# Interleaving the row-maximum units of the first two head pairs, reordering the K/Q placements to match, and a longer, shrinking lead of the maximum pass over the exponential pass

A Trainium2 kernel in raw Bass, reviewed for correctness before it was run.

## The reference

~~~python
import numpy as np
import jax
import jax.numpy as jnp
def _softmax(x, axis=-1):
    return jax.nn.softmax(x, axis=axis)
def _gelu(x):
    return jax.nn.gelu(x, approximate=True)
def _silu(x):
    return jax.nn.silu(x)
def _sigmoid(x):
    return jax.nn.sigmoid(x)
def _layernorm(x, axis=-1, eps=1e-05):
    m = jnp.mean(x, axis=axis, keepdims=True)
    v = jnp.var(x, axis=axis, keepdims=True)
    return (x - m) / jnp.sqrt(v + eps)
def _scatter_add(tgt, idx, src, axis=0):
    return tgt.at[idx].add(src)
def _segment_sum(src, seg, n):
    return jax.ops.segment_sum(src, seg, n)
kernel_name = 'mk_macaron_d1_jaxref_r8_e3f896'
def setup_inputs(seed: int=0):
    np.random.seed(seed)
    _w = jnp.asarray
    def _L0_attn_setup():
        import jax, jax.numpy as jnp
        import numpy as np
        B, S, HID = (2, 256, 128)
        NH = 16
        HD = HID // NH
        BASE = 10000.0
        def rotate_half(x):
            x1, x2 = jnp.split(x, 2, axis=-1)
            return jnp.concatenate((-x2, x1), axis=-1)
        key = jax.random.key(seed)
        ks = jax.random.split(key, 9)
        sc = 1.0 / np.sqrt(HID)
        inp = {'x': jax.random.normal(ks[0], (B, S, HID), dtype=jnp.float32), 'wq': jax.random.normal(ks[1], (HID, HID), dtype=jnp.float32) * sc, 'bq': jnp.zeros((HID,), dtype=jnp.float32), 'wk': jax.random.normal(ks[2], (HID, HID), dtype=jnp.float32) * sc, 'bk': jnp.zeros((HID,), dtype=jnp.float32), 'wv': jax.random.normal(ks[3], (HID, HID), dtype=jnp.float32) * sc, 'bv': jnp.zeros((HID,), dtype=jnp.float32), 'wo': jax.random.normal(ks[4], (HID, HID), dtype=jnp.float32) * sc, 'bo': jnp.zeros((HID,), dtype=jnp.float32)}
        return inp
    _L0_attn_in = _L0_attn_setup()
    def _L0_ffn_setup():
        import jax, jax.numpy as jnp
        import numpy as np
        EPS = 1e-06
        LN_EPS = 1e-05
        def _absmean_core(W):
            gamma = jnp.mean(jnp.abs(W)) + EPS
            Ws = W / gamma
            Wq = jnp.sign(Ws) * jnp.minimum(jnp.round(jnp.abs(Ws)), 1.0)
            return (Wq, gamma)
        @jax.custom_vjp
        def absmean(W):
            return _absmean_core(W)[0]
        def _absmean_fwd(W):
            Wq, gamma = _absmean_core(W)
            return (Wq, gamma)
        def _absmean_bwd(gamma, g):
            return (g / gamma,)
        absmean.defvjp(_absmean_fwd, _absmean_bwd)
        def layernorm(x, w, b, eps=LN_EPS):
            mu = jnp.mean(x, axis=-1, keepdims=True)
            var = jnp.mean((x - mu) ** 2, axis=-1, keepdims=True)
            return (x - mu) * jax.lax.rsqrt(var + eps) * w + b
        key = jax.random.key(seed)
        k1, k2, k3 = jax.random.split(key, 3)
        d, h = (128, 512)
        B, T = (8, 256)
        return {'x': jax.random.normal(k1, (B, T, d), jnp.float32), 'W_fc': jax.random.normal(k2, (h, d), jnp.float32), 'ln_w': jnp.ones((h,), jnp.float32), 'ln_b': jnp.zeros((h,), jnp.float32), 'W_proj': jax.random.normal(k3, (d, h), jnp.float32)}
    _L0_ffn_in = _L0_ffn_setup()
    _d = {'L0_attn_x': _L0_attn_in['x'], 'L0_attn_wq': _L0_attn_in['wq'], 'L0_attn_bq': _L0_attn_in['bq'], 'L0_attn_wk': _L0_attn_in['wk'], 'L0_attn_bk': _L0_attn_in['bk'], 'L0_attn_wv': _L0_attn_in['wv'], 'L0_attn_bv': _L0_attn_in['bv'], 'L0_attn_wo': _L0_attn_in['wo'], 'L0_attn_bo': _L0_attn_in['bo'], 'L0_ffn_W_fc': _L0_ffn_in['W_fc'], 'L0_ffn_ln_w': _L0_ffn_in['ln_w'], 'L0_ffn_ln_b': _L0_ffn_in['ln_b'], 'L0_ffn_W_proj': _L0_ffn_in['W_proj']}
    _x0 = _d['L0_attn_x']
    _d['L0_attn_x'] = jax.random.normal(jax.random.fold_in(jax.random.key(seed), 1), (1, 2048, 128), dtype=_x0.dtype)
    del _x0
    return _d
def reference(L0_attn_x, L0_attn_wq, L0_attn_bq, L0_attn_wk, L0_attn_bk, L0_attn_wv, L0_attn_bv, L0_attn_wo, L0_attn_bo, L0_ffn_W_fc, L0_ffn_ln_w, L0_ffn_ln_b, L0_ffn_W_proj):
    def _L0_attn_ref(x, wq, bq, wk, bk, wv, bv, wo, bo):
        import jax, jax.numpy as jnp
        import numpy as np
        B, S, HID = (2, 256, 128)
        NH = 16
        HD = HID // NH
        BASE = 10000.0
        def rotate_half(x):
            x1, x2 = jnp.split(x, 2, axis=-1)
            return jnp.concatenate((-x2, x1), axis=-1)
        b, s, _ = x.shape
        def proj(w, bias):
            return (x @ w.T + bias).reshape(b, s, NH, HD).transpose(0, 2, 1, 3)
        q = proj(wq, bq)
        k = proj(wk, bk)
        v = proj(wv, bv)
        inv_freq = 1.0 / BASE ** (jnp.arange(0, HD, 2, dtype=jnp.float32) / HD)
        t = jnp.arange(s, dtype=jnp.float32)
        freqs = jnp.einsum('i,j->ij', t, inv_freq)
        emb = jnp.concatenate((freqs, freqs), axis=-1)
        cos = jnp.cos(emb)[None, None]
        sin = jnp.sin(emb)[None, None]
        q = q * cos + rotate_half(q) * sin
        k = k * cos + rotate_half(k) * sin
        scores = jnp.einsum('bhqd,bhkd->bhqk', q, k) / np.sqrt(HD).astype(np.float32)
        attn = jax.nn.softmax(scores, axis=-1)
        out = jnp.einsum('bhqk,bhkd->bhqd', attn, v)
        out = out.transpose(0, 2, 1, 3).reshape(b, s, HID)
        return out @ wo.T + bo
    def _L0_ffn_ref(x, W_fc, ln_w, ln_b, W_proj):
        import jax, jax.numpy as jnp
        import numpy as np
        EPS = 1e-06
        LN_EPS = 1e-05
        def _absmean_core(W):
            gamma = jnp.mean(jnp.abs(W)) + EPS
            Ws = W / gamma
            Wq = jnp.sign(Ws) * jnp.minimum(jnp.round(jnp.abs(Ws)), 1.0)
            return (Wq, gamma)
        @jax.custom_vjp
        def absmean(W):
            return _absmean_core(W)[0]
        def _absmean_fwd(W):
            Wq, gamma = _absmean_core(W)
            return (Wq, gamma)
        def _absmean_bwd(gamma, g):
            return (g / gamma,)
        absmean.defvjp(_absmean_fwd, _absmean_bwd)
        def layernorm(x, w, b, eps=LN_EPS):
            mu = jnp.mean(x, axis=-1, keepdims=True)
            var = jnp.mean((x - mu) ** 2, axis=-1, keepdims=True)
            return (x - mu) * jax.lax.rsqrt(var + eps) * w + b
        h = jnp.einsum('btd,hd->bth', x, absmean(W_fc))
        h = jax.nn.gelu(h, approximate=False)
        h = layernorm(h, ln_w, ln_b)
        return jnp.einsum('bth,dh->btd', h, absmean(W_proj))
    x = L0_attn_x
    x = x + 0.5 * _L0_ffn_ref(_layernorm(x, axis=-1), L0_ffn_W_fc, L0_ffn_ln_w, L0_ffn_ln_b, L0_ffn_W_proj)
    x = x + _L0_attn_ref(_layernorm(x, axis=-1), L0_attn_wq, L0_attn_bq, L0_attn_wk, L0_attn_bk, L0_attn_wv, L0_attn_bv, L0_attn_wo, L0_attn_bo)
    x = x + 0.5 * _L0_ffn_ref(_layernorm(x, axis=-1), L0_ffn_W_fc, L0_ffn_ln_w, L0_ffn_ln_b, L0_ffn_W_proj)
    return x
_drawn_inputs = setup_inputs
def setup_inputs(seed=0):
    import zlib
    import numpy as np
    out = dict(_drawn_inputs(seed))
    spreads = {'L0_attn_bq': (0.0, 0.8),
     'L0_attn_bk': (0.0, 0.8),
     'L0_attn_bv': (0.0, 0.8),
     'L0_attn_bo': (0.0, 0.8),
     'L0_ffn_ln_w': (1.0, 0.2),
     'L0_ffn_ln_b': (0.0, 0.1)}
    factors = {'L0_attn_wq': 8.0, 'L0_attn_wk': 8.0, 'L0_attn_wv': 3.562, 'L0_attn_wo': 3.195}
    for name, (base, spread) in spreads.items():
        noise = np.random.default_rng([zlib.crc32(name.encode()), seed]).standard_normal(out[name].shape)
        drawn = base * np.exp(spread * noise) if base else spread * noise
        out[name] = jnp.asarray(drawn.astype(out[name].dtype))
    for name, factor in factors.items():
        out[name] = (out[name] * factor).astype(out[name].dtype)
    return out
~~~

## The kernel before

This version passed the check below.

Parts that the change does not touch are left out, as marked.

~~~python
from contextlib import ExitStack
import numpy as np
import concourse.bass as bass
from concourse import mybir
F32 = mybir.dt.float32
BF16 = mybir.dt.bfloat16
ALU = mybir.AluOpType
ACT = mybir.ActivationFunctionType
AX = mybir.AxisListType
P = 128
S = 2048
D = 128
H = 512
NH = 16
HD = D // NH
NT = S // P
CT = 4
NC = NT // CT
CS = CT * P
KH = H // P
LN_EPS = 1e-5
ABS_EPS = 1e-6
Q_PART = (0, 1, 0, 1, 2, 0)
K_PART = (0, 1, 1, 0, 0, 2)
HR = 64
R_QK = len(Q_PART) * HD
R_ALL = R_QK + 3
PAIRS = NH // 2
SCALE = float(1.0 / np.sqrt(np.float32(HD)))
VW = 2 * HD
VCOLS = NH * VW + 32 - VW
A_STEP = CT * NC
B_STEP = 2 * NT
QH = CS // 2
PV_LAG = 2
LEAD = 25
PRING = 16
NG = NC * PAIRS
UNITS = NG * A_STEP
TOP_AT = 1
CUT_AT = 3
REC_AT = 6
OUT_AT = 2
ROW_DMAS = 4
OD_DMAS = 4
WIDE_FROM = (2 * (UNITS - LEAD) + 3) // 4 * 4
WIDE = 5
WIDE_OUT_AT = 6
LATE = {(NG - 2, 19): ("O", 0), (NG - 2, 23): ("O", 1), (NG - 2, 31): ("O", 2),
        (NG - 1, 11): ("F", 0), (NG - 1, 15): ("F", 1), (NG - 1, 23): ("F", 2), (NG - 1, 27): ("H", 0)}
WARM = 7
W_DMAS = 9
QK_SEQ = ("K0", "Q0", "K1", "K2", "K3")
UNIT_SEQ = ("K0", "Q0", "K1", "Q1", "K2", "Q2", "K3", "Q3")
PLACE_SEQ = (("K0", 0), ("Q0", 0), ("K1", 0), ("K0", 1), ("Q0", 1), ("K2", 0), ("K1", 1), ("K3", 0), ("K2", 1), ("K3", 1))
UNIT_BANKS = 3
PARTS = 3
VB = 3
PLACE = 4
Q_STEPS = 3
Q_DMAS = len(Q_PART)
C_EXP = 3
C_ONE = 1
C_RING = PRING // 2
def rope_tables():
    inv = (1.0 / 10000.0 ** (np.arange(0, HD, 2, dtype=np.float32) / np.float32(HD))).astype(np.float32)
    ang = (np.arange(S, dtype=np.float32)[:, None] * inv[None, :]).astype(np.float32).astype(np.float64)
    cos = np.concatenate([np.cos(ang), np.cos(ang)], 1)
    sin = np.concatenate([-np.sin(ang), np.sin(ang)], 1)
    both = np.stack([cos, sin], 0).astype(np.float32)
    both = np.broadcast_to(both.reshape(2, S, 1, HD), (2, S, NH, HD)).reshape(2, S, P)
    return np.ascontiguousarray(both.transpose(2, 0, 1))
def macaron(nc, x, wq, bq, wk, bk, wv, bv, wo, bo, w_fc, ln_w, ln_b, w_proj, out):
    rope_dram = nc.inline_tensor(rope_tables(), name="rope_tables").ap()
    q_dram = nc.dram_tensor("q_bounce", [NC - 1, P, 3, CS], BF16, kind="Internal").ap()
    recip_dram = nc.dram_tensor("recip_bounce", [NC - 1, P, CS // HD], F32, kind="Internal").ap()
    with ExitStack() as ctx:
        def sb(name, shape, dt=F32):
            return ctx.enter_context(nc.sbuf_tensor(name, shape, dt))
        def sem(name):
            return ctx.enter_context(nc.semaphore(name))
        ps = ctx.enter_context(nc.psum_tensor("ps", [P, 8, 512], F32))
        psb = ps[:, :, :].bitcast(BF16)
        FC, TP = 0, 7
        PR = (4, 6)
        TB, MB, WB = 4, 5, 6
        A0, EXP, PO = 0, (4, 5, 7), 6
        X = sb("X", [P, NT, D])
        X1 = sb("X1", [P, NT, D])
        X2 = sb("X2", [P, NT, D])
        Y = X1
        XB = sb("XB", [P, NT, D])
        ring = sb("ring", [P, PRING, CS])
        hid = ring[:, 0:KH, :]
        sq = ring[:, KH:2 * KH, :]
        sqsum = ring[:, 2 * KH:2 * KH + 2, :]
        XT = ring[:, 2 * KH + 2:2 * KH + 4, :]
        xn = sb("xn", [P, 2, CT, D])
        st = sb("st", [P, NT, 6])
        mv = sb("mv", [P, NT, 2])
        ve = sb("ve", [P, NT])
        rs = sb("rs", [P, NT])
        mean2 = sb("mean2", [P, CT])
        msq4 = sb("msq4", [P, CT])
        var4 = sb("var4", [P, CT])
        rsh = sb("rsh", [P, CT])
        eps = sb("eps", [P, CT])
        half_neg = sb("half_neg", [P, CT])
        ident = sb("ident", [P, P])
        identb = sb("identb", [P, P], BF16)
        ones = sb("ones", [P, P])
        early = sb("early", [P, 8 * CS])
# ... lines 113 to 130 left out
        WT = sb("WT", [P, 2, D])
        WQK = sb("WQK", [P, 2, 2, D])
# ... lines 133 to 146 left out
        KT = sb("KT", [P, PAIRS, S], BF16)
        QT = sb("QT", [P, PAIRS, S], BF16)
        XF = QT[:, 0:2, :].rearrange("p j n -> p (j n)").bitcast(F32)
        OT = X[:, :, :].rearrange("p t d -> p (t d)")
        OD = rope[:, :, 0:2 * CS].rearrange("p k (c n) -> p c k n", c=2)
        xl = rope[:, :, 2 * CS:4 * CS].rearrange("p a (b t d) -> p a b t d", b=2, t=CT)
        Vx = sb("Vx", [P, NT, VCOLS])
        mh = sb("mh", [P, 2, 2, CT, NC])
        top = sb("top", [P, 2 * CT])
        cuts = sb("cuts", [P, 2, 2 * CT])
# ... lines 157 to 217 left out
        placed = sem("placed")
        place_ev = sem("place_ev")
        q_step = sem("q_step")
        q_out = sem("q_out")
        q_in = [[sem(f"q_in{h}_{c}") for c in range(1, NC)] for h in range(2)]
        m_in = [[sem(f"m_in{h}_{j}") for j in range(PAIRS)] for h in range(2)]
        a_ready = sem("a_ready")
        a_free = sem("a_free")
        b_ready = sem("b_ready")
        p_ready = sem("p_ready")
# ... lines 228 to 247 left out
        def sum_rows(h, kind, half, g):
            j, c = g % PAIRS, g // PAIRS
            r, to = 64 * h + 32 * half + HD * kind, 64 * h + HD * j
            if kind and c < NC - 1:
                n = HD // 2
                return (dense[to + n * half:to + n * (half + 1), c % 2, :],
# ... lines 254 to 258 left out
        def unit_wait(eng, u):
# ... lines 260 to 262 left out
            else:
                eng.wait_ge(unit_kept, u + 1 - sum(owners))
        def late_tiles(bank):
            return ps[:, bank, :].rearrange("p (t d) -> p t d", t=CT)
        def o_tiles(c):
            return late_tiles(A0 + c % 2 if c < NC - 1 else TP)
# ... lines 269 to 278 left out
        def _(sp):
# ... lines 280 to 294 left out
            def sums(g):
                sp.wait_ge(po_free, g + C_ONE + 1)
                if g >= 2 * PAIRS and g % PAIRS == 0:
                    sp.wait_ge(ot_ready, g // PAIRS - 1)
                for kind in range(2):
# ... lines 300 to 316 left out
            rows(0)
            for g in range(NG):
                if g:
                    sums(g - 1)
                if g + 1 < NG:
                    rows(g + 1)
                if g > PAIRS and g % PAIRS == 3:
                    spread(g // PAIRS - 1)
                c = g // Q_STEPS
                if 1 <= c < NC:
                    if g % Q_STEPS == 0:
                        q_bounce(c)
                    else:
                        q_scatter(c, Q_DMAS // 2 * (g % Q_STEPS - 1))
            sums(NG - 1)
            for c in range(NC):
                sp.wait_ge(y_ready, c + 1)
# ... lines 334 to 337 left out
        def _(pool):
# ... lines 339 to 394 left out
            def q_piece(c, piece):
# ... lines 396 to 398 left out
                if piece == 0:
                    pool.wait_ge(unit_kept, 2 * c)
                    g.tensor_tensor(a, a, cosine, ALU.mult).then_inc(q_step, 1)
                    g.tensor_tensor(b, b, sine, ALU.mult).then_inc(q_step, 1)
                elif piece == 1:
                    pool.wait_ge(q_step, done + 2)
                    if c > 1:
# ... lines 406 to 419 left out
            MSTEPS = 4
# ... lines 421 to 446 left out
            def sums(i):
                pool.wait_ge(po_free, i + C_ONE + 1)
                if i >= 2 * PAIRS and i % PAIRS == 0:
                    pool.wait_ge(ot_ready, i // PAIRS - 1)
                for kind in range(2):
# ... lines 452 to 461 left out
            rows(0)
            for i in range(NG):
                if i == NG - 1:
                    for c in range(NC - 1):
                        ln_scale(2, c, c)
                if i:
                    sums(i - 1)
                if i + 1 < NG:
                    cut_max(i + 1)
                    rows(i + 1)
                if i > PAIRS and i % PAIRS == 4:
                    divide(i // PAIRS - 1)
                c = i // Q_STEPS
                if c + 1 < NC:
                    q_piece(c + 1, i % Q_STEPS)
                if 1 <= c < NC and i % Q_STEPS:
                    q_scatter(c, Q_DMAS // 2 * (i % Q_STEPS - 1))
                if i < NC:
                    bias_rows(i)
            for c in range(NC - 1):
                residual(1, c)
            sums(NG - 1)
            ln_scale(2, NC - 1, NC - 1)
            hidden_scale(1, 0)
# ... lines 486 to 490 left out
        def _(dve):
# ... lines 492 to 512 left out
            def abs_rows(n):
                dve.wait_ge((wf_in, wp_in)[n], 16)
                v.tensor_reduce(asum[:, n:n + 1], natural[n], AX.X, ALU.add, apply_absolute_value=True)\
                    .then_inc(abs_sum, 1)
            def ternary(n):
# ... lines 518 to 560 left out
            def add_squares(n):
                for k in range(1, KH):
                    dve.wait_ge(s_ready, n * KH + k + 1)
                    if k == 1 and n >= 2:
                        dve.wait_ge(pr_ready, n - 1)
                    if k > 1:
# ... lines 567 to 574 left out
            def variance(n):
# ... lines 576 to 583 left out
                dve.drain()
                v.tensor_scalar(var4[:, :], var4[:, :], 4.0 * LN_EPS, None, ALU.max).then_inc(h_var, 1)
            def update(n):
                o = results(n % 2)
# ... lines 588 to 600 left out
            def turned_half(x, k):
                s, n, c = QK_SEQ.index(x), "QK".index(x[0]), int(x[1])
                u = 2 * UNIT_SEQ.index(x) + k
                dve.wait_ge(unit_ready, u + 1)
                if s >= 2:
# ... lines 606 to 608 left out
            def turned_sum(x):
                s = QK_SEQ.index(x)
                dve.wait_ge(unit_turned, 2 * s + 2)
                v.tensor_tensor(turn[:, s % 2, 0, :], turn[:, s % 2, 0, :], turn[:, s % 2, 1, :], ALU.add)\
                    .then_inc(whole, 1)
            def rest(x):
                s = QK_SEQ.index(x)
                dve.wait_ge(cut0, s + 1)
                v.tensor_tensor(turn[:, s % 2, 1, :], turn[:, s % 2, 0, :], parts[s % PARTS][:, 0, :], ALU.subtract)\
                    .then_inc(rest_ready, 1)
            def last_part(x):
                s = QK_SEQ.index(x)
                dve.wait_ge(cut1, s + 1)
                v.tensor_tensor(parts[s % PARTS][:, 2, :], turn[:, s % 2, 1, :], parts[s % PARTS][:, 1, :], ALU.subtract)\
                    .then_inc(cut2, 1)
            def values(c):
                dve.wait_ge(v_ready, c + 1)
                v.tensor_tensor(Vx[:, c * CT:(c + 1) * CT, 0:NH * VW].rearrange("p t (h n) -> p t h n", n=VW)[:, :, :, 0:HD],
                                ps[:, VB, :].rearrange("p (t h n) -> p t h n", t=CT, n=HD),
                                biasB[:, 2, :].rearrange("p (h n) -> p h n", n=HD).unsqueeze(1)
                                .broadcast_to([P, CT, NH, HD]), ALU.add).then_inc(v_free, 1)
            add_squares(0)
            variance(0)
            update(0)
            stats1(0)
            add_squares(1)
            norm1(0)
            variance(1)
            add_squares(2)
            update(1)
            stats1(1)
            norm1(1)
            variance(2)
            add_squares(3)
            update(2)
            stats1(2)
            dve.wait_ge(rope_in, 32)
            dve.wait_ge(v_set, 1)
            variance(3)
            turned_half("K0", 0)
            norm1(2)
            values(0)
            turned_half("K0", 1)
            turned_sum("K0")
            update(3)
            turned_half("Q0", 0)
            rest("K0")
            turned_half("Q0", 1)
            values(1)
            stats1(3)
            turned_sum("Q0")
            last_part("K0")
            turned_half("K1", 0)
            rest("Q0")
            turned_half("K1", 1)
            norm1(3)
            turned_sum("K1")
            last_part("Q0")
            values(2)
            turned_half("K2", 0)
            rest("K1")
            turned_half("K2", 1)
            turned_sum("K2")
            last_part("K1")
            turned_half("K3", 0)
            values(3)
            turned_half("K3", 1)
            turned_sum("K3")
            def row_max(n):
                u = n % A_STEP
                q, kb = u % CT, u // CT
                bank = A0 + 2 * (n % 2)
                dve.wait_ge(a_ready, n + 1)
                v.tensor_reduce(mh[:, n // A_STEP % 2, :, q, kb], ps[:, bank:bank + 2, :], AX.X, ALU.max)\
                    .then_inc(a_free, 1)
            def whole_max(i):
                dve.wait_ge(a_free, (i + 1) * A_STEP)
                if i:
                    dve.wait_ge(mp_ready, i)
                v.tensor_reduce(top[:, :], mh[:, i % 2, :, :, :].rearrange("p h q n -> p (h q) n"), AX.X, ALU.max)\
                    .then_inc(top_ready, 1)
            def max_rows(i):
                dve.wait_ge(mp_ready, i + 1)
                if i >= 2:
                    for h in range(2):
                        dve.wait_ge(m_in[h][(i - 2) % PAIRS], 16 * ROW_DMAS * ((i - 2) // PAIRS + 1))
                v.transpose(mrow[:, i % 2, :], mp[:, i % 2, :]).then_inc(rows_ready, 1)
            def reciprocals(c):
                for h in range(2):
                    for x in range(2):
                        dve.wait_ge(o_out[h][x], 16 * OD_DMAS * (c + 1) * PAIRS // 2)
                sums = dense[:, c % 2, :] if c < NC - 1 else OD[:, c % 2, 1, :]
                v.reciprocal(sums, sums).then_inc(od_rec, 1)
            for n in range(UNITS):
                row_max(n)
                if n == 1:
                    rest("K2")
                if n == 2:
                    last_part("K2")
                if n == 4:
                    rest("K3")
                if n == 5:
                    last_part("K3")
                g, u = n // A_STEP, n % A_STEP
                if g and u == TOP_AT - 1:
                    whole_max(g - 1)
                if g and u == CUT_AT - 1:
                    max_rows(g - 1)
                if g > PAIRS and g % PAIRS == 3 and u == REC_AT:
                    reciprocals(g // PAIRS - 1)
            whole_max(NG - 1)
            max_rows(NG - 1)
            def take(c):
                dve.wait_ge(turned, c + 1)
                v.tensor_copy(XF[:, c * CS:(c + 1) * CS].rearrange("p (t d) -> p t d", t=CT), f_tiles(c)).then_inc(taken, 1)
            def output_chunk(c):
                dve.wait_ge(o_ready, c + 1)
                v.tensor_tensor(chunk(X2, c), o_tiles(c), chunk(X2, c), ALU.add).then_inc(x2_ready, 1)
                dve.wait_ge(x2_ready, c + 1)
                row_stats(X2, c, c)
            dve.wait_ge(x2_bias, NC)
            for c in range(NC - 1):
                output_chunk(c)
            dve.wait_ge(b_ready, (NG - 4) * B_STEP)
            for c in range(NC - 1):
                norm_rows(2, X2, c, c)
                if c:
                    take(c - 1)
            take(NC - 2)
            reciprocals(NC - 1)
            dve.wait_ge(od_rec, NC)
            v.tensor_tensor(OT[:, (NC - 1) * CS:NC * CS], OD[:, (NC - 1) % 2, 0, :], OD[:, (NC - 1) % 2, 1, :],
                            ALU.mult).then_inc(ot_ready, 1)
            add_squares(NC)
            output_chunk(NC - 1)
            variance(NC)
            norm_rows(2, X2, NC - 1, NC - 1)
            update(NC)
            add_squares(NC + 1)
            take(NC - 1)
            variance(NC + 1)
            update(NC + 1)
            add_squares(NC + 2)
            variance(NC + 2)
            add_squares(NC + 3)
            update(NC + 2)
            variance(NC + 3)
            update(NC + 3)
        @block.scalar
        def _(act):
            a = nc.scalar
            act.dma_start(lnw[:, :], ln_w.rearrange("(k p) -> p k", p=P), allow_slow_non_contiguous=True)\
                .then_inc(fold_w_in, 16)
            act.dma_start(lnb[:, :], ln_b.rearrange("(k p) -> p k", p=P), allow_slow_non_contiguous=True)\
                .then_inc(w_in, 16)
            for n, w in enumerate((wq, wk, wv, wo)):
                act.dma_start(w_n[:, n, :], w).then_inc(w_in, 16)
            for n, b in enumerate((bq, bk, bv, bo)):
                act.dma_start(biasB[:, n, :], b.partition_broadcast(P)).then_inc(w_in, 16)
            act.wait_ge(consts, 1)
            a.activation(table[:, 0:1], half_neg[:, 0:1], ACT.Gelu)
            act.wait_ge(consts, 2)
            chosen = stacked[:, :].rearrange("p (a h d) -> p a h d", a=2, h=2)
            for n in range(2):
                for r in range(len(Q_PART)):
# ... lines 774 to 795 left out
            def gelu(n, k):
                act.wait_ge(fc_ready, n * KH + k + 1)
                if n and k == 0:
                    act.wait_ge(hid_used, n)
                if n:
                    act.wait_ge(s_ready, (n - 1) * KH + k + 1)
                a.activation(hid[:, k, :], ps[:, FC + k, :], ACT.Gelu).then_inc(h_ready, 1)
            def square(n, k):
                act.wait_ge(h_ready, n * KH + k + 1)
                if n and k == 0:
                    act.wait_ge(sq_ready, n)
                a.activation(sq[:, k, :], hid[:, k, :], ACT.Square).then_inc(s_ready, 1)
# ... lines 808 to 835 left out
            for n in range(2, NC):
                gelus(n)
                squares(n)
            def first_cut(x):
                s = QK_SEQ.index(x)
                act.wait_ge(whole, s + 1)
                if s >= PARTS:
                    act.wait_ge(placed, 2 * PLACE_SEQ.index((QK_SEQ[s - PARTS], 1)) + 2)
                a.copy(parts[s % PARTS][:, 0, :], turn[:, s % 2, 0, :]).then_inc(cut0, 1)
            def second_cut(x):
                s = QK_SEQ.index(x)
                act.wait_ge(rest_ready, s + 1)
                a.copy(parts[s % PARTS][:, 1, :], turn[:, s % 2, 1, :]).then_inc(cut1, 1)
            def keep(c, k):
                u = 2 * UNIT_SEQ.index(f"Q{c}") + k
                act.wait_ge(unit_ready, u + 1)
                act.wait_ge(WpC_ready, 2)
                a.activation(qraw[:, c - 1, k, :], ps[:, u % UNIT_BANKS, :], ACT.Identity, bias=biasT[:, 0, k:k + 1])\
                    .then_inc(unit_kept, 1)
            def put(x, par, half):
                c, first = int(x[1]), 4 * half + par
                act.wait_ge(placed, 2 * PLACE_SEQ.index((x, par)) + half + 1)
                at = ps[:, PLACE + 2 * half:PLACE + 2 * half + 2, :]
                if x[0] == "K":
                    a.activation(KT[:, first:first + 3:2, c * CS:(c + 1) * CS], at, ACT.Identity, bias=k_ones[:, 3:4])\
                        .then_inc(place_ev, 1)
                else:
                    a.copy(QT[:, first:first + 3:2, c * CS:(c + 1) * CS], at).then_inc(place_ev, 1)
            take_xt(4)
            take_xt(5)
            first_cut("K0")
            second_cut("K0")
            keep(1, 0)
            take_xt(6)
            first_cut("Q0")
            put("K0", 0, 0)
            second_cut("Q0")
            keep(1, 1)
            put("K0", 0, 1)
            first_cut("K1")
            keep(2, 0)
            put("Q0", 0, 0)
            take_xt(7)
            second_cut("K1")
            keep(2, 1)
            put("Q0", 0, 1)
            keep(3, 0)
            keep(3, 1)
            put("K1", 0, 0)
            put("K1", 0, 1)
            put("K0", 1, 0)
            put("K0", 1, 1)
            first_cut("K2")
            put("Q0", 1, 0)
            put("Q0", 1, 1)
            first_cut("K3")
            second_cut("K2")
            put("K2", 0, 0)
            put("K2", 0, 1)
            put("K1", 1, 0)
            put("K1", 1, 1)
            second_cut("K3")
            put("K3", 0, 0)
            put("K3", 0, 1)
            put("K2", 1, 0)
            put("K2", 1, 1)
            put("K3", 1, 0)
            put("K3", 1, 1)
            def exp_tile(g, k):
                n = g * B_STEP + k
                act.wait_ge(b_ready, n + 1)
                if k % 2 == 0:
                    act.wait_ge(pv_done, n // 2 + 1)
                a.activation(ring[:, n % PRING, :], ps[:, exp_bank(n), :], ACT.Exp, scale=SCALE).then_inc(p_ready, 1)
            def take_out(g):
                act.wait_ge(pv_done, (g + 1) * NT + C_RING)
                if g >= 2:
                    for h in range(2):
                        act.wait_ge(o_out[h][g % 2], 16 * OD_DMAS * (g // 2))
                a.copy(outT[:, g % 2, :], ps[:, PO, 0:QH]).then_inc(po_free, 1)
            for g in range(NG):
                for k in range(B_STEP):
                    exp_tile(g, k)
                    if g and k == (OUT_AT if g * B_STEP < WIDE_FROM else WIDE_OUT_AT):
                        take_out(g - 1)
            take_out(NG - 1)
            for n in range(NC, 2 * NC):
                gelus(n)
                squares(n)
        @block.tensor
        def _(pe):
            t = nc.tensor
            def put_xt(n):
                pe.wait_ge(xn_ready, n + 1)
                bank = TP if n < NC else VB
                if n:
                    pe.wait_ge(xt_ready, n)
                if n == NC:
                    pe.wait_ge(h_ready, NC * KH)
                elif n > NC:
                    pe.wait_ge(v_free, n - NC)
                for i in range(CT):
                    last = t.transpose(ps[:, bank, i * P:(i + 1) * P], xn[:, n % 2, i, :], ident[:, :])
                last.then_inc(xt_done, 1)
            def expand_block(n, k):
                c = n % NC
                if n:
                    pe.wait_ge(h_ready, (n - 1) * KH + k + 1)
                t.matmul(ps[:, FC + k, :], WfcT[:, k * P:(k + 1) * P], XF[:, c * CS:(c + 1) * CS],
                         start=True, stop=True).then_inc(fc_ready, 1)
            def expand(n):
                for k in range(KH):
                    expand_block(n, k)
            def warm(n, bank):
                for _ in range(n):
                    t.matmul(ps[:, bank, 0:H], identb[:, :], warm_in[:, :], start=True, stop=True)
            def sum_abs(n):
                pe.wait_ge(abs_sum, n + 1)
                t.matmul(ps[:, MB, n:n + 1], ones[:, :], asum[:, n:n + 1], start=True, stop=True).then_inc(abs_all, 1)
            def turn_ternary(n):
# ... lines 956 to 975 left out
            def out_tile(i, parity):
                bank = PR[parity] + i // 2
                return ps[:, bank, i % 2 * (D + 2):(i % 2 + 1) * (D + 2)]
            def contract(n):
                pe.wait_ge(h_ready, (n + 1) * KH)
# ... lines 981 to 1000 left out
            def unit(x, k):
                u, n, c = 2 * UNIT_SEQ.index(x) + k, "QK".index(x[0]), int(x[1])
                pe.wait_ge(xt_ready, NC + c + 1)
                if u >= UNIT_BANKS:
# ... lines 1005 to 1010 left out
            def value_rows(c):
# ... lines 1012 to 1014 left out
                last.then_inc(v_ready, 1)
            def place_half(x, par, half):
                s, n, at = QK_SEQ.index(x), "QK".index(x[0]), PLACE_SEQ.index((x, par))
                pe.wait_ge(cut2, s + 1)
                if at:
                    pe.wait_ge(place_ev, 2 * at + half - 1)
                else:
                    pe.wait_ge(x1_ready, NC)
# ... lines 1023 to 1026 left out
                last.then_inc(placed, 1)
            pe.wait_ge(consts, 1)
            sum_abs(0)
            warm(WARM, FC)
            turn_ternary(0)
            sum_abs(1)
            put_xt(0)
            pe.wait_ge(wfc_ready, 1)
            pe.wait_ge(xt_ready, 1)
            expand_block(0, 0)
            expand_block(0, 1)
            turn_ternary(1)
            expand_block(0, 2)
            expand_block(0, 3)
            other_weights()
            put_xt(1)
            pe.wait_ge(xt_ready, 2)
            expand(1)
            put_xt(2)
            contract(0)
            put_xt(3)
            sum_squares(0)
            contract(1)
            expand(2)
            sum_squares(1)
            contract(2)
            expand(3)
            sum_squares(2)
            contract(3)
            put_xt(4)
            sum_squares(3)
            units("K0")
            value_rows(0)
            units("Q0")
            put_xt(5)
            pe.wait_ge(xt_ready, NC + 2)
            value_rows(1)
            units("K1")
            unit("Q1", 0)
            put_xt(6)
            place_half("K0", 0, 0)
            unit("Q1", 1)
            place_half("K0", 0, 1)
            units("K2")
            value_rows(2)
            unit("Q2", 0)
            place_half("Q0", 0, 0)
            put_xt(7)
            unit("Q2", 1)
            place_half("Q0", 0, 1)
            units("K3")
            value_rows(3)
            units("Q3")
            for half in range(2):
                place_half("K1", 0, half)
            def max_mm(m):
                n, x = m // 2, m % 2
                g, u = n // A_STEP, n % A_STEP
                j, c = g % PAIRS, g // PAIRS
                h, q, kb = 1 - x, u % CT, u // CT
                rows = slice(HR * h, HR * h + R_QK)
                if x == 0:
                    if n >= 2:
                        pe.wait_ge(a_free, n - 1)
                    elif n == 0:
                        for last in range(2 * len(UNIT_SEQ) - UNIT_BANKS, 2 * len(UNIT_SEQ)):
                            unit_wait(pe, last)
                        pe.wait_ge(v_free, NC)
                    if g == 0 and q == 0:
                        pe.wait_ge(place_ev, 2 * max(PLACE_SEQ.index((y, 0)) for y in ("Q0", f"K{kb}")) + 1)
                    if g == 1 and u == 0:
                        pe.wait_ge(place_ev, 2 * len(PLACE_SEQ))
                    if c and j == 0 and u == 0:
                        for part in range(2):
                            pe.wait_ge(q_in[part][c - 1], 16 * Q_DMAS)
                at = c * CS + q * P
                mm = t.matmul(ps[:, A0 + 2 * (n % 2) + h, :], QT[rows, j, at:at + P],
                              KT[rows, j, kb * CS:(kb + 1) * CS], start=True, stop=True)
                if x:
                    mm.then_inc(a_ready, 1)
            def exp_mm(g, k):
                kt, h = k // 2, k % 2
                n, j, c = g * B_STEP + k, g % PAIRS, g // PAIRS
                rows = slice(HR * h, HR * h + R_ALL)
                if k == 0:
                    for x in range(2):
                        pe.wait_ge(m_in[x][j], (c + 1) * 16 * ROW_DMAS)
                if n >= WIDE_FROM + WIDE:
                    pe.wait_ge(p_ready, n - WIDE + 1 + C_EXP)
                elif n >= WIDE_FROM + C_EXP:
                    pe.wait_ge(a_free, UNITS)
                elif n >= C_EXP:
                    pe.wait_ge(p_ready, n + 1)
                t.matmul(ps[:, exp_bank(n), :], KT[rows, j, kt * P:(kt + 1) * P], QT[rows, j, c * CS:(c + 1) * CS],
                         start=True, stop=True).then_inc(b_ready, 1)
            def pv_tile(n):
                g, kt = n // NT, n % NT
                if kt == 0:
                    pe.wait_ge(po_free, g + C_ONE)
                pe.wait_ge(p_ready, 2 * (n + 1) + C_EXP)
                for h in range(2):
                    col = (2 * (g % PAIRS) + h) * VW
                    for half in range(2):
                        r = 64 * h + 32 * half
                        mm = t.matmul(ps[r:r + 32, PO, 0:QH], Vx[:, kt, col:col + 32],
                                      ring[:, (2 * n + h) % PRING, half * QH:(half + 1) * QH],
                                      start=(kt == 0), stop=(kt == NT - 1))
                mm.then_inc(pv_done, 1)
            def late(kind, c):
                if kind == "O":
                    pe.wait_ge(ot_ready, c + 1)
                    if c < NC - 1:
                        pe.wait_ge(a_free, UNITS)
                        if c >= 2:
                            pe.wait_ge(x2_ready, c - 1)
                    for i in range(CT):
                        at = c * CS + i * P
                        last = t.matmul(o_tiles(c)[:, i, :], OT[:, at:at + P], WT[:, 1, :], start=True, stop=True)
                    last.then_inc(o_ready, 1)
                elif kind == "H":
                    pe.wait_ge(taken, 2)
                    expand_block(NC, 0)
                else:
                    pe.wait_ge(xn_ready, c + 2 * NC + 1)
                    if c == NC - 1:
                        pe.wait_ge(h_ready, (c - 1 + NC) * KH + 2)
                    for i in range(CT):
                        last = t.transpose(f_tiles(c)[:, i, :], xl[:, c // 2, c % 2, i, :], ident[:, :])
                    last.then_inc(turned, 1)
            for n in range(LEAD):
                max_mm(2 * n)
                max_mm(2 * n + 1)
                if n == 1:
                    place_half("K0", 1, 0)
                    place_half("K0", 1, 1)
                if n == 2:
                    place_half("Q0", 1, 0)
                if n == 3:
                    place_half("Q0", 1, 1)
                if n == 5:
                    place_half("K2", 0, 0)
                    place_half("K2", 0, 1)
                if n == 6:
                    place_half("K1", 1, 0)
                if n == 7:
                    place_half("K1", 1, 1)
                if n == 9:
                    place_half("K3", 0, 0)
                    place_half("K3", 0, 1)
                if n == 10:
                    place_half("K2", 1, 0)
                if n == 11:
                    place_half("K2", 1, 1)
                if n == 12:
                    place_half("K3", 1, 0)
                if n == 13:
                    place_half("K3", 1, 1)
                if n > A_STEP:
                    warm(1, EXP[1])
            for g in range(NG):
                for k in range(B_STEP):
                    n = g * B_STEP + k
                    exp_mm(g, k)
                    if k % 2 and n + 2 * LEAD < 2 * UNITS:
                        max_mm(n - 1 + 2 * LEAD)
                        max_mm(n + 2 * LEAD)
                    if n < WIDE_FROM:
                        if k % 2 and n // 2 >= PV_LAG:
                            pv_tile(n // 2 - PV_LAG)
                    elif k % 4 == 1 and n > WIDE_FROM + 1:
                        pv_tile(n // 2 - PV_LAG - 2)
                        pv_tile(n // 2 - PV_LAG - 1)
                    if (g, k) in LATE:
                        late(*LATE[g, k])
            pv_tile(NG * NT - 4)
            pv_tile(NG * NT - 3)
            pe.wait_ge(taken, NC - 1)
            expand_block(NC, 1)
            pv_tile(NG * NT - 2)
            pv_tile(NG * NT - 1)
            pe.wait_ge(p_ready, NG * B_STEP + C_EXP)
            expand_block(NC, 2)
            expand_block(NC, 3)
            pe.wait_ge(po_free, NG + C_ONE)
            expand(NC + 1)
            contract(NC)
            late("O", NC - 1)
            sum_squares(NC)
            expand(NC + 2)
            pe.wait_ge(x2_ready, NC)
            contract(NC + 1)
            late("F", NC - 1)
            sum_squares(NC + 1)
            contract(NC + 2)
            pe.wait_ge(taken, NC)
            expand(NC + 3)
            sum_squares(NC + 2)
            contract(NC + 3)
            sum_squares(NC + 3)
_INS = ['L0_attn_x', 'L0_attn_wq', 'L0_attn_bq', 'L0_attn_wk', 'L0_attn_bk', 'L0_attn_wv', 'L0_attn_bv',
        'L0_attn_wo', 'L0_attn_bo', 'L0_ffn_W_fc', 'L0_ffn_ln_w', 'L0_ffn_ln_b', 'L0_ffn_W_proj']
_OUTS = [((1, S, D), 'float32')]
def kernel(**inputs):
    import numpy as _np
    import concourse.bacc as _bacc
    from concourse import mybir as _mybir
    from concourse.bass_utils import run_bass_kernel_spmd as _run
    nc = _bacc.Bacc("TRN2", target_bir_lowering=False, num_devices=1)
    arrays, args = {}, []
    for name in _INS:
        a = _np.ascontiguousarray(inputs[name])
        arrays[f"in_{name}_dram"] = a
        args.append(nc.dram_tensor(f"in_{name}_dram", a.shape, _mybir.dt.from_np(a.dtype), kind="ExternalInput").ap())
    for i, (shape, dtype) in enumerate(_OUTS):
        dt = _mybir.dt.from_np(_np.dtype(dtype))
        args.append(nc.dram_tensor(f"out_{i}_dram", shape, dt, kind="ExternalOutput").ap())
    macaron(nc, *args)
    r = _run(nc, [arrays], core_ids=[0])
    return r.results[0]["out_0_dram"]
~~~

## The change

The row-maximum pass runs ahead of the exponential pass on the tensor engine. At the start it stalls on K blocks that are not yet placed. The change takes the units of groups 0 and 1 in turns by K block, so that blocks already placed serve both groups, and moves the `K1` odd placement ahead of `K2` to match. The prelude grows from 25 to 34 units. The lead then falls back to 25, one unit every 28 steps, so the tail of the kernel keeps its old timing.

~~~diff
--- before.py
+++ after.py
@@ -32,9 +32,11 @@
 A_STEP = CT * NC
 B_STEP = 2 * NT
 QH = CS // 2
 PV_LAG = 2
+LEAD_FIRST = 34
 LEAD = 25
+LEAD_STEP = 28
 PRING = 16
 NG = NC * PAIRS
 UNITS = NG * A_STEP
 TOP_AT = 1
@@ -42,8 +44,12 @@
 REC_AT = 6
 OUT_AT = 2
 ROW_DMAS = 4
 OD_DMAS = 4
+TURNS = ((0, 0), (1, 0), (0, 1), (1, 1), (0, 2), (0, 3), (1, 2), (1, 3))
+ORDER = [(g, q, kb) for g, kb in TURNS for q in range(CT)]
+ORDER += [(g, u % CT, u // CT) for g in range(2, NG) for u in range(A_STEP)]
+LAST_OF = [max(n for n, (of, _, _) in enumerate(ORDER) if of == g) for g in range(NG)]
 WIDE_FROM = (2 * (UNITS - LEAD) + 3) // 4 * 4
 WIDE = 5
 WIDE_OUT_AT = 6
 LATE = {(NG - 2, 19): ("O", 0), (NG - 2, 23): ("O", 1), (NG - 2, 31): ("O", 2),
@@ -51,9 +57,9 @@
 WARM = 7
 W_DMAS = 9
 QK_SEQ = ("K0", "Q0", "K1", "K2", "K3")
 UNIT_SEQ = ("K0", "Q0", "K1", "Q1", "K2", "Q2", "K3", "Q3")
-PLACE_SEQ = (("K0", 0), ("Q0", 0), ("K1", 0), ("K0", 1), ("Q0", 1), ("K2", 0), ("K1", 1), ("K3", 0), ("K2", 1), ("K3", 1))
+PLACE_SEQ = (("K0", 0), ("Q0", 0), ("K1", 0), ("K0", 1), ("Q0", 1), ("K1", 1), ("K2", 0), ("K3", 0), ("K2", 1), ("K3", 1))
 UNIT_BANKS = 3
 PARTS = 3
 VB = 3
 PLACE = 4
@@ -674,16 +680,15 @@
             values(3)
             turned_half("K3", 1)
             turned_sum("K3")
             def row_max(n):
-                u = n % A_STEP
-                q, kb = u % CT, u // CT
+                g, q, kb = ORDER[n]
                 bank = A0 + 2 * (n % 2)
                 dve.wait_ge(a_ready, n + 1)
-                v.tensor_reduce(mh[:, n // A_STEP % 2, :, q, kb], ps[:, bank:bank + 2, :], AX.X, ALU.max)\
+                v.tensor_reduce(mh[:, g % 2, :, q, kb], ps[:, bank:bank + 2, :], AX.X, ALU.max)\
                     .then_inc(a_free, 1)
             def whole_max(i):
-                dve.wait_ge(a_free, (i + 1) * A_STEP)
+                dve.wait_ge(a_free, LAST_OF[i] + 1)
                 if i:
                     dve.wait_ge(mp_ready, i)
                 v.tensor_reduce(top[:, :], mh[:, i % 2, :, :, :].rearrange("p h q n -> p (h q) n"), AX.X, ALU.max)\
                     .then_inc(top_ready, 1)
@@ -708,13 +713,13 @@
                 if n == 4:
                     rest("K3")
                 if n == 5:
                     last_part("K3")
+                if n - TOP_AT in LAST_OF:
+                    whole_max(LAST_OF.index(n - TOP_AT))
+                if n - CUT_AT in LAST_OF:
+                    max_rows(LAST_OF.index(n - CUT_AT))
                 g, u = n // A_STEP, n % A_STEP
-                if g and u == TOP_AT - 1:
-                    whole_max(g - 1)
-                if g and u == CUT_AT - 1:
-                    max_rows(g - 1)
                 if g > PAIRS and g % PAIRS == 3 and u == REC_AT:
                     reciprocals(g // PAIRS - 1)
             whole_max(NG - 1)
             max_rows(NG - 1)
@@ -889,13 +894,13 @@
             put("Q0", 1, 0)
             put("Q0", 1, 1)
             first_cut("K3")
             second_cut("K2")
-            put("K2", 0, 0)
-            put("K2", 0, 1)
             put("K1", 1, 0)
             put("K1", 1, 1)
             second_cut("K3")
+            put("K2", 0, 0)
+            put("K2", 0, 1)
             put("K3", 0, 0)
             put("K3", 0, 1)
             put("K2", 1, 0)
             put("K2", 1, 1)
@@ -1080,24 +1085,24 @@
             for half in range(2):
                 place_half("K1", 0, half)
             def max_mm(m):
                 n, x = m // 2, m % 2
-                g, u = n // A_STEP, n % A_STEP
+                g, q, kb = ORDER[n]
                 j, c = g % PAIRS, g // PAIRS
-                h, q, kb = 1 - x, u % CT, u // CT
+                h = 1 - x
                 rows = slice(HR * h, HR * h + R_QK)
                 if x == 0:
                     if n >= 2:
                         pe.wait_ge(a_free, n - 1)
                     elif n == 0:
                         for last in range(2 * len(UNIT_SEQ) - UNIT_BANKS, 2 * len(UNIT_SEQ)):
                             unit_wait(pe, last)
                         pe.wait_ge(v_free, NC)
-                    if g == 0 and q == 0:
-                        pe.wait_ge(place_ev, 2 * max(PLACE_SEQ.index((y, 0)) for y in ("Q0", f"K{kb}")) + 1)
-                    if g == 1 and u == 0:
+                    if g < 2 and q == 0:
+                        pe.wait_ge(place_ev, 2 * max(PLACE_SEQ.index((y, g)) for y in ("Q0", f"K{kb}")) + 1)
+                    if g == 2 and q == 0 and kb == 0:
                         pe.wait_ge(place_ev, 2 * len(PLACE_SEQ))
-                    if c and j == 0 and u == 0:
+                    if c and j == 0 and q == 0 and kb == 0:
                         for part in range(2):
                             pe.wait_ge(q_in[part][c - 1], 16 * Q_DMAS)
                 at = c * CS + q * P
                 mm = t.matmul(ps[:, A0 + 2 * (n % 2) + h, :], QT[rows, j, at:at + P],
@@ -1152,9 +1157,9 @@
                         pe.wait_ge(h_ready, (c - 1 + NC) * KH + 2)
                     for i in range(CT):
                         last = t.transpose(f_tiles(c)[:, i, :], xl[:, c // 2, c % 2, i, :], ident[:, :])
                     last.then_inc(turned, 1)
-            for n in range(LEAD):
+            for n in range(LEAD_FIRST):
                 max_mm(2 * n)
                 max_mm(2 * n + 1)
                 if n == 1:
                     place_half("K0", 1, 0)
@@ -1163,34 +1168,39 @@
                     place_half("Q0", 1, 0)
                 if n == 3:
                     place_half("Q0", 1, 1)
                 if n == 5:
+                    place_half("K1", 1, 0)
+                if n == 6:
+                    place_half("K1", 1, 1)
+                if n == 8:
                     place_half("K2", 0, 0)
+                if n == 9:
                     place_half("K2", 0, 1)
-                if n == 6:
-                    place_half("K1", 1, 0)
-                if n == 7:
-                    place_half("K1", 1, 1)
-                if n == 9:
+                if n == 11:
                     place_half("K3", 0, 0)
+                if n == 12:
                     place_half("K3", 0, 1)
-                if n == 10:
+                if n == 14:
                     place_half("K2", 1, 0)
-                if n == 11:
+                if n == 15:
                     place_half("K2", 1, 1)
-                if n == 12:
+                if n == 17:
                     place_half("K3", 1, 0)
-                if n == 13:
+                if n == 18:
                     place_half("K3", 1, 1)
-                if n > A_STEP:
+                if n > 27:
                     warm(1, EXP[1])
+            lead = LEAD_FIRST
             for g in range(NG):
                 for k in range(B_STEP):
                     n = g * B_STEP + k
                     exp_mm(g, k)
-                    if k % 2 and n + 2 * LEAD < 2 * UNITS:
-                        max_mm(n - 1 + 2 * LEAD)
-                        max_mm(n + 2 * LEAD)
+                    if k % 2 and lead > LEAD and n // 2 % LEAD_STEP == LEAD_STEP - 1:
+                        lead -= 1
+                    elif k % 2 and n + 2 * lead < 2 * UNITS:
+                        max_mm(n - 1 + 2 * lead)
+                        max_mm(n + 2 * lead)
                     if n < WIDE_FROM:
                         if k % 2 and n // 2 >= PV_LAG:
                             pv_tile(n // 2 - PV_LAG)
                     elif k % 4 == 1 and n > WIDE_FROM + 1:
~~~

## The check

The check is the build for the chip, then a run in the instruction-level simulator with its race detector on. The run must end, and the outputs must be finite and agree with the reference within bounds. The ways it can end:

A. it passes
B. a data race: two accesses to the same memory (SBUF, PSUM or DRAM) that nothing orders, a PSUM bank conflict among them
C. a semaphore race: a wait that different increments can meet, or an increment or clear that is not ordered with a wait and can change what the wait sees
D. deadlock or hang: instructions wait on each other for ever, whether the build finds the cycle, the simulator stops, or the run times out
E. NaN or inf turns up in an output or on the way
F. wrong values: finite, but they differ from the reference by more than the check allows
G. a read of memory that was never written or still holds another tile's data, or an access out of bounds
H. the build refuses the kernel: no space, an operand or instruction that the hardware rules do not allow, or a check of the builder such as low-precision accumulation
I. the chip stops the program with an error

## The review, before the run

**Placement order.** Three orders must agree.
- `PLACE_SEQ` is now K0e, Q0e, K1e, K0o, Q0o, K1o, K2e, K3e, K2o, K3o.
- TensorE issues `place_half` in that order: three before the loop, then at n = 1, 2/3, 5/6, 8/9, 11/12, 14/15, 17/18.
- ScalarE's `put` calls follow the same order after the move.

So `placed` and `place_ev` keep counting the right event. `first_cut("K2")` and `first_cut("K3")` still wait for `placed` 8 and 10, because the indices of K0o and Q0o did not move.

**Waits before the maximum matmuls.** `put` with half 0 fills pairs 0,2 or 1,3, so `2 * index + 1` is the right count for j = 0 and j = 1.
- Group 0 waits for 3, 5, 13, 15 at units 0, 8, 16, 20.
- Group 1 waits for 9, 11, 17, 19 at units 4, 12, 24, 28.
- Unit 32, the first of group 2, waits for all 20. It lies in the prelude, so `exp_mm` and `pv_tile` cannot touch banks 4–7 too early.
- `warm(1, EXP[1])` writes bank 5 from n = 28. The last reader of that bank is `put("K3", 1, 0)`, event 19, which unit 28 waited for.

**Cycle around the cuts.**
- VectorE stops at `last_part("K2")` after `row_max(2)`. It needs `second_cut("K2")`, which follows `put("Q0", 1, 1)` and so TensorE's n = 3. Unit 3 needs `a_free` 2, which is met.
- VectorE stops at `last_part("K3")` after `row_max(5)`. `second_cut("K3")` now follows `put("K1", 1, 1)`, so it needs the placement at n = 6. Unit 6 needs `a_free` 5, which `row_max(4)` gave.
- `place_half("K2", 0, 0)` at n = 8 needs `cut2` 4 and `place_ev` 11, both available.

**`mh` and `top`.**
- `LAST_OF` is 23, 31, 47, …, so `whole_max(0)` runs at n = 24 after `a_free` 24 and `whole_max(1)` at n = 32 after `a_free` 32.
- Group 2 first overwrites `mh[:, 0]` at `row_max(32)`. `max_rows(0)` at n = 26 waits on `mp_ready`, which follows the read in `whole_max(0)`.
- `top` stays guarded by `mp_ready`, and `mrow` by `m_in`.
- From group 2 on, both trigger points equal the old ones.

**Longer lead: the least trusted place.**
- For i from 2 to 30, `max_rows(i)` runs after `row_max(16i+18)` and needs `cut_max(i)`. GpSimd issues that after `sums(i-2)`, so after `take_out(i-2)`.
- `take_out(i-2)` needs PV tile 16i−17, issued in TensorE step 16i−15, behind maximum unit 16i−15+lead.
- With VectorE held at `row_max(16i+18)`, `pe.wait_ge(a_free, n - 1)` lets units through up to 16i+20. The lead may therefore be at most 35.
- It is 34. For i = 2, step 17 issues unit 51, which needs `a_free` 50, and 51 are done. This is close but live.
- In the other direction, `exp_mm(g, 0)` needs units through 16g+18, so a lead of at least 19. The minimum is 25.

**Lead decrement.** Skips fall at steps 27, 55, …, 251. Step 26 issues unit 60 and step 28 issues unit 28+33 = 61, so no unit is lost or repeated. The lead is 25 from step 251, and unit 511 goes out at step 486 (n = 973), before `WIDE_FROM` = 976. The tail is unchanged.

**Later Q chunks.** Unit 128 waits for `q_in` at step 97, in exp group 6. The last scatter is issued in iteration 5 of SP and GpSimd, behind `take_out(4)` (step 81) and `max_rows(6)` (unit 114). Unit 256 has more room. `reciprocals(0)` at n = 182 needs `take_out(7)` from step 129, also clear.

**Other reuse.** `parts[2]` (K1) is not refilled by a later cut. `parts[0]` and `parts[1]` are refilled only after both placements of their previous owner. Maximum banks 0–3 keep the same `a_ready`/`a_free` handshake. Puts of K2/K3 even write pairs 0,2,4,6 while group 1 reads pair 1, so those bytes are disjoint.

**Numerics and build.** The same maxima reach the same `mh` cells. `ORDER` covers each (g, q, kb) once, and no shape or dtype changes. The remaining doubt is the omitted GpSimd and SP code, which could rely on the old order.

A 88%, B 4%, C 1%, D 4%, E 0.5%, F 1.5%, G 0.5%, H 0.3%, I 0.2%

Forecast: A

## The result

The version passed the check. It also gave the right result on a Trainium2 chip.

## An earlier try

An earlier version of this change failed with a data race:

~~~text
PsumBankConflict: PSUM bank conflict (core 0): PE WRITE(ps) and the earlier Activation READ(ps) both use PSUM bank 5, partitions 0-31, and nothing orders them: the earlier instruction is Activation instruction #114 and engine PE is only synchronized with Activation instructions through #113. Two engines may not access one 2048-byte PSUM bank within the same 32-partition quadrant at the same time, reads included and whether or not their bytes overlap (here partitions 0-127 on Activation and 0-127 on PE): the bank is one single-ported RAM per partition and the hardware does not arbitrate. On trn2 the NEFF runs to completion and NRT reports TRAINIUM_NC_ERROR_TYPE_PSUM_COLLISION (NRT_EXEC_COMPLETED_WITH_ERR, code 1004), a colliding read can return corrupted data and a colliding Activation or DVE write is mostly dropped; measured for every pairing of a PE write, an Activation read or write and a DVE read or write in one block, clean across quadrants and across banks. Order the two with a semaphore wait, or put them on different banks. (neuron-cc's scheduler fences such pairs, in a pass concourse does not run; Tile serializes the accesses to each PSUM bank.)
[cut]
~~~

From that version to this one:

~~~diff
--- before.py
+++ after.py
@@ -1182,19 +1182,19 @@
                     place_half("K3", 0, 1)
                 if n == 14:
                     place_half("K2", 1, 0)
                 if n == 15:
                     place_half("K2", 1, 1)
                 if n == 17:
                     place_half("K3", 1, 0)
                 if n == 18:
                     place_half("K3", 1, 1)
-                if n > 19:
+                if n > 27:
                     warm(1, EXP[1])
             lead = LEAD_FIRST
             for g in range(NG):
                 for k in range(B_STEP):
                     n = g * B_STEP + k
                     exp_mm(g, k)
                     if k % 2 and lead > LEAD and n // 2 % LEAD_STEP == LEAD_STEP - 1:
                         lead -= 1
                     elif k % 2 and n + 2 * lead < 2 * UNITS:
~~~

## Which parts matter

Each of these was run through the same check:

- the change without its part at lines 55 to 685 (from `PLACE_SEQ = (("K0", 0), ("Q0", 0), ("K1", 0), ("K0", 1), ("Q0", 1), ("`) of the kernel before: deadlocked ("DeadlockException: Deadlock detected! / simulate(): machine quiescent with 49 timeline(s) still parked — deadlock: /   core 0 I-1618: parked on SemWait { wait: SyncWait { sync_type: semaphore, id: 151, ant_name: Some("cut1"), wait_mode: sem_ge_imm, wait_value: Some(5), wait_reg: None }, receive_overhead_ns: 7 }")

## Why

**Bank 5, the warm-up matmuls and the last placement.**
- `put(x, par, half)` on ScalarE reads banks `PLACE + 2 * half` and the next, so every half-0 put reads bank 5. The last is `put("K3", 1, 0)`, `place_ev` 19.
- `warm(1, EXP[1])` on TensorE writes bank 5. By n = 18 TensorE has passed `place_half("K3", 1, 1)`, whose wait is `2 * at + half - 1` = 18, one short.
- Units 20 and 24 wait for 15 and 17, which add nothing. Unit 28 is the first to wait for 19 (group 1, `K3`), and `max_mm` stands before `warm` in the loop body. The gate `n > 27` therefore starts on the first safe trip.
- The earlier try had `n > 19`, so trips 20 to 27 wrote bank 5 with only 18 puts awaited. The detector reported a PE write against an Activation read of bank 5, synchronised one instruction short. That agrees with the count, and the gate is the only line that differs between the two versions.
- In the kernel before, the gate was `n > A_STEP`, and unit 16 waited for all 20 events. The interleaving moved that full wait to unit 32.

**The three placement orders.**
- `PLACE_SEQ` supplies the numbers that `place_half`, `put` and `first_cut` wait on. TensorE and ScalarE follow hand-written call orders, and all three must agree.
- The run without the part from line 55 to 685 restores the old `PLACE_SEQ` and keeps the new call orders. K1 odd then has index 6.
- TensorE has placed five pairs (`placed` 10) when it reaches `place_half("K1", 1, 0)` at n = 5, where it waits for `place_ev` 11. It would place K2 even only later, at n = 8.
- ScalarE has done ten puts. Its eleventh is `put("K1", 1, 0)`, which waits for `placed` 13. Each engine waits for the other.
- `second_cut("K3")` stands behind that put, so `last_part("K3")` on VectorE never sees `cut1` 5. That is the parked wait the tool prints; the rest is by count.
- In the final version the index is 5. The same put waits for `placed` 11 and `place_half` waits for `place_ev` 9, both reachable. `place_half("K1", 1, 1)` at n = 6 lets ScalarE reach `second_cut("K3")`; unit 6 needs `a_free` 5, and VectorE has done row maxima 0 to 5.

**The row-maximum buffers.** `row_max` and `max_mm` both take `(g, q, kb)` from `ORDER`, so a product and its cell in `mh` agree. `LAST_OF` begins 23, 31, 47. `whole_max(0)` therefore runs at n = 24, and group 2 first overwrites `mh[:, 0]` at n = 32.

**The lead of 34.** For i from 2 to 30, `max_rows(i)` follows `row_max(16i + 18)`. It waits for `mp_ready`, which by the visible loop comes from `cut_max(i)`, after `sums(i - 2)`. That needs PV tile 16i − 17, which TensorE issues at pair step 16i − 15, behind unit 16i − 15 + lead. With lead 34 this is unit 16i + 19, needing `a_free` 16i + 18, and 16i + 19 have been given. By the same count a lead of 36 would hang (not run).

**The decrement.** The nine skips fall at steps 27 to 251. Step 26 issues unit 60 and step 28 issues unit 61, so none is lost.

**What is not settled.** The left-out run reverts `PLACE_SEQ` together with the `row_max` and `whole_max` edits, so it says nothing of those two alone. The lead's limit rests on reading only, and the body of `cut_max` is not printed.

## On a chip

The version also gave the right result on a Trainium2 chip, so nothing was left open for that run. One good run does not prove ordering at every timing: the Trainium skill's page "PSUM — Partial Sum Buffer" says colliding accesses to one bank and quadrant are not arbitrated and can return wrong data, even near the edge of the overlap without an error. For the warm-up writes to bank 5 the safety rests on the code, namely unit 28's wait for `place_ev` 19.

## The review in hindsight

The forecast of A was right. The step that decided it was the one on bank 5: "The last reader of that bank is `put("K3", 1, 0)`, event 19, which unit 28 waited for." It found the last reader, numbered its event and matched it with the first unit that waits for it. The same count condemns the earlier gate at 20, which failed with a bank conflict.

The opening step, "Three orders must agree", was equally to the point: the run with the old `PLACE_SEQ` deadlocked. The review also checked the stop of VectorE at `last_part("K3")`, the one parked wait that the tool message prints.

It named the longer lead as the place of least trust. Its bound of 35 holds by count, but no run shown tests it. The faults that the runs did show lay in the warm-up gate and the placement order, both of which the review had closed with numbers. One count is loose: the review says that `exp_mm(g, 0)` needs units through 16g + 18, but for g = 0 it needs them through 26, because `LAST_OF[0]` is 23 and `CUT_AT` is 3. The first group therefore needs a prelude of at least 27 units, not 19; the prelude of 34 covers it, so the verdict does not change.

## What to carry to other kernels

When work is reordered, find every line that was safe only because an earlier wait happened to stand before it. Here the warm-up gate had leaned on a full wait at unit 16 that moved to unit 32, and an early gate became a PSUM bank conflict. Number the last reader's event and the largest count the writer has awaited; one short, with nothing else ordering the two, is a race.

Where semaphore values come from an index into a sequence table, check that table against the call order on each engine. With the table left in the old order and the calls in the new one, the kernel deadlocked.
